# A change to a kernel

A Trainium2 kernel in raw Bass for eight cores. Each change is traced through the code before it is run; then its result is given, and at the end why.

## The inputs

From the reference program:

~~~python
kernel_name = 'mk_seq_postln_d1_jaxref_1024_c28d5e'
def setup_inputs(seed: int = 0):
    np.random.seed(seed)
    _w = jnp.asarray
    def _L0_attn_setup():
        import jax, jax.numpy as jnp
        import numpy as np
        DIM = 1024
        B, S = (4, 4096)
        key = jax.random.key(seed)
        ks = jax.random.split(key, 8)
        scale = 1.0 / np.sqrt(DIM)
        x = jax.random.normal(ks[0], (B, S, DIM), dtype=jnp.float32)
        Wk = jax.random.normal(ks[1], (DIM, DIM), dtype=jnp.float32) * scale
        Wv = jax.random.normal(ks[2], (DIM, DIM), dtype=jnp.float32) * scale
        Wr = jax.random.normal(ks[3], (DIM, DIM), dtype=jnp.float32) * scale
        Wo = jax.random.normal(ks[4], (DIM, DIM), dtype=jnp.float32) * scale
        time_decay = jax.random.normal(ks[5], (DIM,), dtype=jnp.float32) * 0.01 - 5.0
        time_first = jax.random.normal(ks[6], (DIM,), dtype=jnp.float32) * 0.01
        return {'x': x, 'Wk': Wk, 'Wv': Wv, 'Wr': Wr, 'Wo': Wo, 'time_decay': time_decay, 'time_first': time_first}
    _L0_attn_in = _L0_attn_setup()
    def _L0_ffn_setup():
        import jax, jax.numpy as jnp
        import numpy as np
        IN_F = 1024
        OUT_F = 1024
        N_EXPERTS = 8
        TOP_K = 2
        key = jax.random.key(seed)
        ks = jax.random.split(key, 5)
        scale_in = 1.0 / np.sqrt(IN_F)
        x = jax.random.normal(ks[0], (4, 2048, IN_F), dtype=jnp.float32)
        W_experts = jax.random.uniform(ks[1], (N_EXPERTS, OUT_F, IN_F), jnp.float32, -scale_in, scale_in)
        b_experts = jax.random.uniform(ks[2], (N_EXPERTS, OUT_F), jnp.float32, -scale_in, scale_in)
        W_router = jax.random.uniform(ks[3], (N_EXPERTS, IN_F), jnp.float32, -scale_in, scale_in)
        b_router = jax.random.uniform(ks[4], (N_EXPERTS,), jnp.float32, -scale_in, scale_in)
        return {'x': x, 'W_experts': W_experts, 'b_experts': b_experts, 'W_router': W_router, 'b_router': b_router}
    _L0_ffn_in = _L0_ffn_setup()
    _d = {
        "L0_attn_x": _L0_attn_in["x"],
        "L0_attn_Wk": _L0_attn_in["Wk"],
        "L0_attn_Wv": _L0_attn_in["Wv"],
        "L0_attn_Wr": _L0_attn_in["Wr"],
        "L0_attn_Wo": _L0_attn_in["Wo"],
        "L0_attn_time_decay": _L0_attn_in["time_decay"],
        "L0_attn_time_first": _L0_attn_in["time_first"],
        "L0_ffn_W_experts": _L0_ffn_in["W_experts"],
        "L0_ffn_b_experts": _L0_ffn_in["b_experts"],
        "L0_ffn_W_router": _L0_ffn_in["W_router"],
        "L0_ffn_b_router": _L0_ffn_in["b_router"],
    }
    _x0 = _d["L0_attn_x"]
    _d["L0_attn_x"] = jax.random.normal(jax.random.fold_in(jax.random.key(seed), 1), (8, 2048, 1024), dtype=_x0.dtype)
    del _x0
    return _d
~~~

## The kernel

This version passes the check below. Parts that the changes do not touch are left out, as marked.

~~~python
import numpy as np
import concourse.bass as bass
import concourse.mybir as mybir
from concourse.bass_utils import run_bass_kernel_spmd
from contextlib import ExitStack
F32 = mybir.dt.float32
BF16 = mybir.dt.bfloat16
I32 = mybir.dt.int32
AF = mybir.ActivationFunctionType
ALU = mybir.AluOpType
AX = mybir.AxisListType
T = 2048
D = 1024
DC = 8
NE = 8
NCH = 4
TT = 16
TA = 10
TB = TT - TA
# ... lines 20 to 25 stand in the diff
    nc = bass.Bass("TRN2", target_bir_lowering=False)
    xh = nc.dram_tensor("xh", [NCH, 4, 128, 1024], F32, kind="ExternalInput").ap()
    xt = nc.dram_tensor("xt", [T, D], F32, kind="ExternalInput").ap()
    wp = nc.dram_tensor("wp", [DC, 3, 128, 1024], F32, kind="ExternalInput").ap()
    wo = nc.dram_tensor("wo", [D, D], F32, kind="ExternalInput").ap()
    we = nc.dram_tensor("we", [NE, D, D], F32, kind="ExternalInput").ap()
    wrt = nc.dram_tensor("wrt", [128, DC * NE], F32, kind="ExternalInput").ap()
# ... lines 33 to 36 left out
    out = nc.dram_tensor("out", [T, D], F32, kind="ExternalOutput").ap()
    xs_d = nc.dram_tensor("xs_d", [NT * 128, D], BF16).ap()
    ys_d = nc.dram_tensor("ys_d", [NT * 128, D], BF16).ap()
    with ExitStack() as outer:
        def osb(name, shape, dt=F32, st=outer):
# ... lines 42 to 47 stand in the diff
        low_q = osb("low_q", [128, 128], BF16)
        sum_q = osb("sum_q", [128, 128], BF16)
        one24 = osb("one24", [128, 24], BF16)
        wrt_sb = osb("wrt_sb", [128, DC * NE], BF16)
        brt_sb = osb("brt_sb", [128, NE])
# ... lines 53 to 58 left out
        eidx = osb("eidx", [128, NE])
        kthr = osb("kthr", [128, 32])
        jidx = osb("jidx", [128, NT])
# ... lines 62 to 74 stand in the diff
        ohA, ohB = osb("ohA", [128, 16 * TA]), osb("ohB", [128, 16 * TB])
        rca, rcb = osb("rca", [128, 8 * TA]), osb("rcb", [128, 8 * TA])
        rcc = osb("rcc", [128, 16 * TA])
        rcd = osb("rcd", [128, 8 * TB])
        selb = osb("selb", [128, 8 * TA], BF16)
        incb = osb("incb", [128, 8 * TA], BF16)
        mx1, mx2 = osb("mx1", [128, TT]), osb("mx2", [128, TT])
# ... lines 82 to 87 left out
        te = osb("te", [1, NT], I32)
        slot = osb("slot", [128, 2 * TT], I32)
        gate = osb("gate", [128, 2 * TT])
        den = osb("den", [128, TT])
        gdA, gdB = osb("gdA", [128, 8 * TA], BF16), osb("gdB", [128, 8 * TB], BF16)
        with ExitStack() as ph0:
            iota_c = osb("iota_c", [128, 128], I32, ph0)
# ... lines 95 to 125 stand in the diff
        d_x = [None] + [sem(f"d_x{c}") for c in range(1, NCH)]
        d_w = [sem(f"d_w{i}") for i in range(24)]
        d_we = [sem(f"d_we{e}") for e in range(NE)]
        d_xr = [sem(f"d_xr{i}") for i in range(3)]
        d_zero = sem("d_zero")
# ... lines 131 to 139 stand in the diff
        pe_v, pe_k, pe_r = sem("pe_v"), sem("pe_k"), sem("pe_r")
# ... lines 141 to 150 stand in the diff
        def xcol(c, dc):
            o = 7 * 1024 + dc % 2 * 512
            return W[c % 2 * 4 + dc // 2][:, o:o + 512]
        def wcol(ec, kind, dc):
            n = ec * 3 + kind
# ... lines 156 to 162 stand in the diff
        def _(g):
            def xpiece(c, i, s):
# ... lines 165 to 169 left out
            def expert(e, dcs=range(DC)):
                for dc in dcs:
                    g.dma_start(out=W[dc][:, e * 1024:(e + 1) * 1024],
                                in_=we[e, dc * 128:(dc + 1) * 128, :]).then_inc(d_we[e], 16)
# ... lines 174 to 190 left out
            g.dma_start(out=wob[:].rearrange("p (dc o) -> p dc o", dc=DC),
                        in_=wo.rearrange("(dc p) o -> p dc o", p=128)).then_inc(d_wo, 16)
            g.dma_start(out=wrt_sb[:], in_=wrt[:, :]).then_inc(d_wrt, 16)
            g.wait_ge(pe_r, 8)
# ... lines 195 to 198 left out
            g.wait_ge(pe_r, 16)
            for i in range(4):
                xpiece(3, i, d_x[3])
            expert(2)
            expert(3)
            def scatter(tiles, s):
                for t in tiles:
                    for k in range(2):
                        g.indirect_dma_start(
# ... lines 208 to 250 stand in the diff
            def unit(c, ec, kinds=(0, 1, 2)):
                u = c * DC + ec
                for kind in kinds:
                    done = (pe_v, pe_k, pe_r)[kind]
                    n = 3 * u + kind
                    if c == 0:
                        t.wait_ge(d_w[ec * 3 + kind], 16)
                    if c and ec == 0 and kind == 0:
                        t.wait_ge(d_x[c], 64)
                    if n >= 4:
                        t.wait_ge((v_ev, kv_done, th_ev)[(n - 4) % 3], (n - 4) // 3 + 1)
                    for dc in range(DC):
                        if n == 0 and dc % 2 == 0:
                            t.wait_ge(d_x0[dc // 2], 16)
                        ins = t.matmul(psP[n % 4][:, :], wcol(ec, kind, dc), xcol(c, dc),
                                       start=(dc == 0), stop=(dc == DC - 1))
# ... lines 267 to 284 stand in the diff
                        ins = t.matmul(ps[:, h * 512:(h + 1) * 512],
                                       X1[:, i * 1024 + dc * 128:i * 1024 + (dc + 1) * 128],
# ... lines 287 to 330 stand in the diff
                        t.wait_ge(d_we[e], 16 * DC)
                    t.wait_ge(te_done, 1)
                if j == EARLY:
# ... lines 334 to 348 stand in the diff
                for v in (col, col + 512):
                    for dc in range(DC):
                        t.free_register(t.to_reg(v * 2 + (W0 + dc * 16384)))
                    t.free_register(t.to_reg(v * 2))
                t.free_register(t.to_reg(col + 512))
# ... lines 354 to 362 stand in the diff
                    src = (bass.AP(gdA, i, [[8 * TA, 128], [TA, 8]]) if i < TA
                           else bass.AP(gdB, i - TA, [[8 * TB, 128], [TB, 8]]))
                    ins = t.transpose(psT[0:8, k * 128:(k + 1) * 128], src, ident[:])
                ins.then_inc(pe_gt, 1)
            def bias(i):
                t.wait_ge(gT_ev, i // 8 + 1)
                if i == 0:
                    t.wait_ge(d_bex, 16)
                    t.wait_ge(slot_done, 2)
                else:
                    t.wait_ge(bia_done, i)
                for h, ps in ((0, psB), (1, psR)):
                    ins = t.matmul(ps[:, :], gT[:, i % 8 * 128:(i % 8 + 1) * 128], bexb[:, h * 512:(h + 1) * 512],
# ... lines 376 to 481 stand in the diff
            nstep = 0
            def step(ins):
                nonlocal nstep
                nstep += 1
                ins.then_inc(dve_step, 1)
                v.wait_ge(dve_step, nstep)
            def ts(o, i, s1, op0, s2=None, op1=None):
                if op1 is None:
                    return v.tensor_scalar(out=o, in0=i, scalar1=s1, scalar2=None, op0=op0)
                return v.tensor_scalar(out=o, in0=i, scalar1=s1, scalar2=s2, op0=op0, op1=op1)
            def tt(o, a, b, op):
                return v.tensor_tensor(out=o, in0=a, in1=b, op=op)
            def unit(c, ec):
# ... lines 495 to 497 left out
                v.wait_ge(pe_k, u + 1)
                if u:
                    v.wait_ge(attn_done, u)
                tt(kv[:], psP[(3 * u + 1) % 4][:, :], vb[b][:], ALU.mult).then_inc(kv_done, 1)
# ... lines 502 to 509 left out
                if c < NCH - 1:
                    v.tensor_copy(out=carry[:, ec:ec + 1], in_=st[:, 512:513])
                step(v.scalar_tensor_tensor(out=kv[:], in0=kv[:], scalar=eucol[:, ec:ec + 1],
                                            in1=st[:, 0:512], op0=ALU.mult, op1=ALU.add))
                v.wait_ge(th_ev, u + 1)
                v.scalar_tensor_tensor(
                    out=bass.AP(X1, c * 4096 + ec * 128, [[TT * 1024, 128], [1024, 4], [1, 128]]),
# ... lines 517 to 537 stand in the diff
                    return bass.AP(buf, o, [[buf.shape[1], 128], [nt, 8], [1, nt]])
                def te_(buf, o=0):
                    return bass.AP(buf, o, [[buf.shape[1], 128], [1, nt], [nt, 8]])
                def per_tile(buf):
                    return bass.AP(buf, grp * TA, [[buf.shape[1], 128], [0, 8], [1, nt]])
# ... lines 543 to 555 left out
            def top2(grp):
# ... lines 557 to 572 left out
                v.tensor_tensor_scan(out=incb[:, 0:n], data0=(segA, segB)[grp][:, 0:n], data1=selb[:, 0:n],
                                     initial=0.0, op0=ALU.mult, op1=ALU.add).then_inc(sel_done, 1)
            def slots(grp):
                nt, et, te_, per_tile, per_exp = views(grp)
# ... lines 577 to 583 stand in the diff
                    step(tt(cmpb[:, 0:256].rearrange("p (e k) -> p e k", e=8), cnt,
                            bass.AP(kthr, 0, [[32, 128], [0, 8], [1, 32]]), ALU.is_ge))
                    step(v.reduce_sum(out=bass.AP(segs, 0, [[32, 128], [1, 8], [24, 2]]),
                                      in_=cmpb[:, 0:256].rearrange("p (e g k) -> p e g k", e=8, g=2), axis=AX.X))
# ... lines 588 to 593 left out
                    src, lim, beg = rk, per_exp(segs), per_exp(cbeg)
                else:
# ... lines 596 to 607 left out
                    src, lim, beg = et(rcd), per_exp(segs, 24), per_exp(tsm)
# ... lines 609 to 613 left out
                ts(bass.AP(slot, grp * TA, [[2 * TT, 128], [TT, 2], [1, nt]]), both, 128.0,
                   ALU.mult).then_inc(slot_done, 1)
# ... lines 616 to 629 left out
                ts(te[:, js], tec[:, js], 1024.0, ALU.mult).then_inc(te_done, 1)
            def gates(grp):
                nt, et, te_, per_tile, per_exp = views(grp)
                lg, gd = ((lgA, gdA), (lgB, gdB))[grp]
                t0 = grp * TA
                own = slice(t0, t0 + nt)
                n = nt * 8
                tt(et(rca), et(lg), per_tile(mx1), ALU.subtract).then_inc(dl_done, 1)
                v.wait_ge(ex_done, grp + 1)
                step(v.reduce_sum(out=den[:, own], in_=te_(rcb), axis=AX.X))
                step(v.reciprocal(out=den[:, own], in_=den[:, own]))
                step(tt(et(rcb), et(rcb), per_tile(den), ALU.mult))
                both = pairs(grp, rcb)
                v.tensor_copy(out=bass.AP(gate, t0, [[2 * TT, 128], [TT, 2], [1, nt]]), in_=both)
                tt(gd[:, 0:n], rcc[:, 0:n], rcc[:, n:2 * n], ALU.add).then_inc(gate_done, 1)
            def bias(i):
                v.wait_ge(pe_bia, i + 1)
                if i == 0:
                    v.wait_ge(d_scA, 16 * 2 * TA)
                for h, ps in ((0, psB), (1, psR)):
                    o = i * 1024 + h * 512
# ... lines 651 to 671 stand in the diff
                ins.then_inc(dg_done, 1)
            v.memset(sum_q[:], 1.0 / 128)
            v.memset(one24[:], 1.0)
            v.memset(eps[:], EPS)
            v.memset(segA[:], 1.0)
            v.memset(segB[:], 1.0)
            v.memset(X1[:, 15 * 1024:16 * 1024], 0.0).then_inc(zero_done, 1)
# ... lines 679 to 684 left out
            ts(low_q[:], iota_c[:], 0.0, ALU.is_le, -1.0 / 128, ALU.mult).then_inc(consts_done, 1)
# ... lines 686 to 694 left out
            v.wait_ge(d_zero, 16)
            norm(8)
            norm(9)
            for ec in range(DC):
                unit(3, ec)
# ... lines 700 to 727 stand in the diff
            def step(ins):
                nonlocal nstep
                nstep += 1
                ins.then_inc(act_step, 1)
                s.wait_ge(act_step, nstep)
            s.preload_act_table_set("exp_and_others")
# ... lines 734 to 738 left out
            s.wait_ge(consts_done, 1)
            def vcopy(c, ec):
                u = c * DC + ec
                s.wait_ge(pe_v, u + 1)
                if u >= 2:
                    s.wait_ge(kv_done, u - 1)
                s.activation(out=vb[u % 2][:], in_=psP[3 * u % 4][:, :], func=AF.Copy,
                             scale=0.5).then_inc(v_ev, 1)
            def rgate(c, ec):
                u = c * DC + ec
                s.wait_ge(pe_r, u + 1)
                if u >= 2:
# ... lines 751 to 793 stand in the diff
                s.wait_ge(dl_done, grp + 1)
                s.activation(out=rcb[:, 0:n], in_=rca[:, 0:n], func=AF.Exp).then_inc(ex_done, 1)
            def gtc(b):
                s.wait_ge(pe_gt, b + 1)
                s.copy(out=gT[:], in_=psT[0:8, :]).then_inc(gT_ev, 1)
# ... lines 799 to 886 stand in the diff
                    sy.wait_ge(d_scA, 16 * 2 * TA)
# ... lines 888 to 904 stand in the diff
           L0_attn_time_decay, L0_attn_time_first,
           L0_ffn_W_experts, L0_ffn_b_experts, L0_ffn_W_router, L0_ffn_b_router):
    global _NC_CACHE
    B = L0_attn_x.shape[0]
    assert L0_attn_x.shape == (8, T, D)
# ... lines 910 to 935 left out
~~~

## The check

Each version is built for the chip and then run in the instruction-level simulator with its race detector on. The run must end, and the outputs must be finite and agree with the reference within bounds. A version can fail by a data race, a semaphore race, a deadlock, NaN or inf, wrong values, a read of memory that it has not written, or a refusal by the build. The simulator fills memory that was never written with NaN and refuses most reads of bytes that still belong to an earlier tile.

## Change 1, to the kernel above

~~~diff
--- before.py
+++ after.py
@@ -20,6 +20,7 @@
 EARLY = 13
 NT = 39
 ATILES = 27
+TD = 8
 EPS = 1e-5
 W0 = 16512
 def build_nc():
@@ -42,6 +43,9 @@
             return st.enter_context(nc.sbuf_tensor(name, shape, dt))
         def sem(name):
             return outer.enter_context(nc.semaphore(name))
+        with ExitStack() as end:
+            zt = [osb(f"zt{i}", [128, 1024], F32, end) for i in range(TT - TD)]
+            gt = [[osb(f"gt{i}_{k}", [128, 1024], BF16, end) for k in range(2)] for i in range(TB)]
         W = [osb(f"W{dc}", [128, NE * 1024], BF16) for dc in range(DC)]
         X1 = osb("X1", [128, TT * 1024], BF16)
         ident = osb("ident", [128, 128], BF16)
@@ -62,13 +66,12 @@
         segA = osb("segA", [128, 8 * TA], BF16)
         segB = osb("segB", [128, 8 * TB], BF16)
         bns = osb("bns", [128, 24])
-        mv = osb("mv", [128, 4])
+        mv1, mv2 = osb("mv1", [128, 2 * TT]), osb("mv2", [128, 2 * TT])
         rs1 = osb("rs1", [128, TT])
         nm1 = osb("nm1", [128, TT])
         rs2 = osb("rs2", [128, TT])
         nm2 = osb("nm2", [128, TT])
-        var1, neg1 = osb("var1", [128, TT]), osb("neg1", [128, TT])
-        var2, neg2 = osb("var2", [128, TT]), osb("neg2", [128, TT])
+        neg1, neg2 = osb("neg1", [128, TT]), osb("neg2", [128, TT])
         lnv = osb("lnv", [128, 2 * TT])
         eps = osb("eps", [128, 1])
         lgA, lgB = osb("lgA", [128, 8 * TA]), osb("lgB", [128, 8 * TB])
@@ -95,31 +98,35 @@
             cmpA = osb("cmpA", [128, 32 * 8], BF16, ph0)
         ph1 = outer.enter_context(ExitStack())
         kv = osb("kv", [128, 512], F32, ph1)
-        st = osb("st", [128, 513], F32, ph1)
         vb = [osb(f"vb{i}", [128, 512], BF16, ph1) for i in range(2)]
         th = [osb(f"th{i}", [128, 512], F32, ph1) for i in range(2)]
+        st = osb("st", [128, 513], F32, ph1)
         xr = [osb(f"xr{i}", [128, 1024], F32, ph1) for i in range(3)]
         x1T = osb("x1T", [128, 1024], BF16, ph1)
         wob = osb("wob", [128, DC * 1024], BF16, ph1)
         ph1.close()
-        xs = [osb(f"xs{i}", [128, 1024], BF16) for i in range(3)]
         xsT = [osb(f"xsT{i}", [128, 1024], BF16) for i in range(2)]
+        with ExitStack() as ph3:
+            x1Tb = [osb(f"x1Tb{i}", [128, 1024], BF16, ph3) for i in range(2)]
+        gT = osb("gT", [NE, 1024], BF16)
+        bexb = osb("bexb", [NE, D], BF16)
+        xsT.append(osb("xsT2", [128, 1024], BF16))
         yb = [osb(f"yb{i}", [128, 1024], BF16) for i in range(3)]
-        g1b = [osb(f"g1b{i}", [128, 1024], BF16) for i in range(2)]
-        g2b = [osb(f"g2b{i}", [128, 1024], BF16) for i in range(2)]
-        bexb = osb("bexb", [NE, D], BF16)
-        gT = osb("gT", [NE, 1024], BF16)
+        g1b = [osb(f"g1b{i}", [128, 1024], BF16) for i in range(3)]
+        g2b = [osb(f"g2b{i}", [128, 1024], BF16) for i in range(3)]
         with ExitStack() as ph2:
             cmpB = osb("cmpB", [128, 26 * 24], BF16, ph2)
         z = [osb(f"z{i}", [128, 1024]) for i in range(3)]
+        def x1T_of(i):
+            return x1Tb[i - 13] if i in (13, 14) else x1T
         psR = outer.enter_context(nc.psum_tensor("psR", [128, 512], F32))
+        psY = outer.enter_context(nc.psum_tensor("psY", [128, 1024], F32))
         with ExitStack() as q1:
             psT = q1.enter_context(nc.psum_tensor("psT", [128, 1024], BF16))
-            psY = q1.enter_context(nc.psum_tensor("psY", [128, 1024], F32))
-            psP = [q1.enter_context(nc.psum_tensor(f"psP{i}", [128, 512], F32)) for i in range(4)]
         psB = outer.enter_context(nc.psum_tensor("psB", [128, 512], F32))
-        psX = [outer.enter_context(nc.psum_tensor(f"psX{i}", [128, 1024], BF16)) for i in range(2)]
-        pr = [outer.enter_context(nc.psum_tensor(f"pr{i}", [128, 1024], F32)) for i in range(2)]
+        with ExitStack() as q2:
+            psP = [q2.enter_context(nc.psum_tensor(f"psP{i}", [128, 512], F32)) for i in range(4)]
+        pr = [outer.enter_context(nc.psum_tensor(f"pr{i}", [128, 1024], F32)) for i in range(2)] + [psY]
         d_small = sem("d_small")
         d_wrt, d_bex, d_wo = sem("d_wrt"), sem("d_bex"), sem("d_wo")
         d_x0 = [sem(f"d_x0_{i}") for i in range(4)]
@@ -131,9 +138,12 @@
         d_scA, d_scB = sem("d_scA"), sem("d_scB")
         d_xs = [sem(f"d_xs{i}") for i in range(3)]
         d_ys = [sem(f"d_ys{i}") for i in range(3)]
-        d_g1 = [sem(f"d_g1_{i}") for i in range(2)]
-        d_g2 = [sem(f"d_g2_{i}") for i in range(2)]
+        d_g1 = [sem(f"d_g1_{i}") for i in range(3)]
+        d_g2 = [sem(f"d_g2_{i}") for i in range(3)]
+        d_gt = [sem(f"d_gt{i}") for i in range(TB)]
+        d_x1T = sem("d_x1T")
         d_out = [sem(f"d_out{i}") for i in range(3)]
+        d_outt = sem("d_outt")
         zero_done = sem("zero_done")
         iota_done, consts_done = sem("iota_done"), sem("consts_done")
         lam_done, decay_done = sem("lam_done"), sem("decay_done")
@@ -141,10 +151,10 @@
         v_ev, kv_done, th_ev, attn_done = sem("v_ev"), sem("kv_done"), sem("th_ev"), sem("attn_done")
         dve_step, act_step = sem("dve_step"), sem("act_step")
         pe_y, y_done, ln_done, x1_done = sem("pe_y"), sem("y_done"), sem("ln_done"), sem("x1_done")
-        pe_tp, x1T_ev, pe_rt = sem("pe_tp"), sem("x1T_ev"), sem("pe_rt")
+        pe_rt = sem("pe_rt")
         sel_done, pe_rank, slot_done, te_done = sem("sel_done"), sem("pe_rank"), sem("slot_done"), sem("te_done")
         dl_done, ex_done, gate_done = sem("dl_done"), sem("ex_done"), sem("gate_done")
-        pe_ft, xsT_ev, pe_fm, yb_ev = sem("pe_ft"), sem("xsT_ev"), sem("pe_fm"), sem("yb_ev")
+        pe_fm, yb_ev = sem("pe_fm"), sem("yb_ev")
         pe_gt, gT_ev, pe_bia, bia_done = sem("pe_gt"), sem("gT_ev"), sem("pe_bia"), sem("bia_done")
         dg_done, pe_sum = sem("dg_done"), sem("pe_sum")
         z1_done, z_done, ln2_done, o_done = sem("z1_done"), sem("z_done"), sem("ln2_done"), sem("o_done")
@@ -156,7 +166,7 @@
             o = (4 + n // 8) * 1024 + dc * 128
             return W[n % 8][:, o:o + 128]
         def dcol_of(i, k):
-            o = (i - TA) * 1024 + k * 128
+            o = ((i - TD) * 2 + k) * 128
             return X1[:, o:o + 128]
         block = outer.enter_context(nc.Block())
         @block.gpsimd
@@ -208,43 +218,44 @@
                             out=xs_d,
                             out_offset=bass.IndirectOffsetOnAxis(ap=slot[:, k * TT + t:k * TT + t + 1], axis=0),
                             in_=X1[:, t * 1024:(t + 1) * 1024], in_offset=None).then_inc(s, 16)
+            def over_block(n):
+                g.wait_ge((pe_v, pe_k, pe_r)[n % 3], 24 + n // 3 + 1)
+                expert(4 + n // 8, (n % 8,))
             g.wait_ge(pe_r, 24)
             expert(7, range(4))
-            g.wait_ge(pe_k, 27)
-            expert(4)
+            for n in range(15):
+                over_block(n)
             g.wait_ge(d_zero, 16)
             g.wait_ge(slot_done, 1)
             g.wait_ge(x1_done, TA)
             scatter(range(0, 4), d_scA)
-            g.wait_ge(pe_v, 30)
-            expert(5)
-            scatter(range(4, 7), d_scA)
-            g.wait_ge(pe_k, 31)
-            expert(6, range(4))
-            scatter(range(7, TA), d_scA)
+            for n in range(15, 24):
+                over_block(n)
             g.wait_ge(pe_r, 32)
-            expert(6, range(4, 8))
             expert(7, range(4, 8))
+            scatter(range(4, TA), d_scA)
             g.wait_ge(slot_done, 2)
             g.wait_ge(x1_done, TT)
             scatter(range(TA, TT), d_scB)
+            g.wait_ge(pe_rt, TT)
             g.dma_start(out=bexb[:], in_=bex[:, :]).then_inc(d_bex, 16)
-            for t in range(TT):
-                if t == 0:
-                    for i in range(3):
-                        g.wait_ge(d_ys[i], 16 * len(range(i, ATILES, 3)))
-                if t == TA:
-                    for i in range(3):
-                        g.wait_ge(d_ys[i], 16 * len(range(i, NT, 3)))
-                if t - 2 >= TA:
-                    g.wait_ge(pe_sum, t - 1 - TA)
-                elif t >= 2:
-                    g.wait_ge(z_done, t - 1)
-                for k, (dst, s) in enumerate(((g1b, d_g1), (g2b, d_g2))):
-                    g.indirect_dma_start(
-                        out=dst[t % 2][:], out_offset=None, in_=ys_d[0:(ATILES if t < TA else NT) * 128, :],
-                        in_offset=bass.IndirectOffsetOnAxis(ap=slot[:, k * TT + t:k * TT + t + 1], axis=0)
-                    ).then_inc(s[t % 2], 16)
+            def gather(t, k, dst, s):
+                g.indirect_dma_start(
+                    out=dst[:], out_offset=None, in_=ys_d[0:(ATILES if t < TA else NT) * 128, :],
+                    in_offset=bass.IndirectOffsetOnAxis(ap=slot[:, k * TT + t:k * TT + t + 1], axis=0)
+                ).then_inc(s, 16)
+            for i in range(3):
+                g.wait_ge(d_ys[i], 16 * len(range(i, ATILES, 3)))
+            for t in range(TA):
+                if t >= 3:
+                    g.wait_ge(z_done, t - 2)
+                gather(t, 0, g1b[t % 3], d_g1[t % 3])
+                gather(t, 1, g2b[t % 3], d_g2[t % 3])
+            for i in range(3):
+                g.wait_ge(d_ys[i], 16 * len(range(i, NT, 3)))
+            for t in range(TA, TT):
+                gather(t, 0, gt[t - TA][0], d_gt[t - TA])
+                gather(t, 1, gt[t - TA][1], d_gt[t - TA])
         @block.tensor
         def _(t):
             te_reg = t.alloc_register("te_reg")
@@ -267,18 +278,15 @@
                     ins.then_inc(done, 1)
             def omm(i):
                 c = i // 4
-                ps = psY if i < 13 else pr[(i - 13) % 2]
+                ps = pr[i - 13] if i in (13, 14) else psY
                 if i == 0:
                     t.wait_ge(d_wo, 16)
-                if i < 13:
-                    if i:
-                        t.wait_ge(y_done, i)
-                elif i < 15:
+                if i in (13, 14):
                     t.wait_ge(v_ev, 32)
                     t.wait_ge(kv_done, 32)
                     t.wait_ge(th_ev, 32)
-                else:
-                    t.wait_ge(y_done, 14)
+                elif i:
+                    t.wait_ge(y_done, min(i, 13))
                 for dc in range(DC):
                     t.wait_ge(attn_done, c * DC + dc + 1)
                     for h in range(2):
@@ -287,44 +295,25 @@
                                        wob[:, dc * 1024 + h * 512:dc * 1024 + (h + 1) * 512],
                                        start=(dc == 0), stop=(dc == DC - 1))
                 ins.then_inc(pe_y, 1)
-            def otr(i):
-                t.wait_ge(x1_done, i + 1)
-                if i == 0:
-                    t.wait_ge(consts_done, 1)
-                else:
-                    t.wait_ge(x1T_ev, i)
-                for dc in range(DC):
-                    ins = t.transpose(psT[:, dc * 128:(dc + 1) * 128],
-                                      X1[:, i * 1024 + dc * 128:i * 1024 + (dc + 1) * 128], ident[:])
-                ins.then_inc(pe_tp, 1)
             def ort(i):
-                t.wait_ge(x1T_ev, i + 1)
+                t.wait_ge(d_x1T, 16 * (i + 1))
                 if i == 0:
                     t.wait_ge(d_wrt, 16)
                 if i == TA:
                     t.wait_ge(slot_done, 1)
                 for dc in range(DC):
-                    ins = t.matmul(psR[:, i * 8:(i + 1) * 8], x1T[:, dc * 128:(dc + 1) * 128],
+                    ins = t.matmul(psR[:, i * 8:(i + 1) * 8], x1T_of(i)[:, dc * 128:(dc + 1) * 128],
                                    wrt_sb[:, dc * 8:(dc + 1) * 8], start=(dc == 0), stop=(dc == DC - 1))
                 ins.then_inc(pe_rt, 1)
             def rank(grp):
                 nt = (TA, TB)[grp]
                 n, o = nt * 8, 128
                 t.wait_ge(sel_done, grp + 1)
+                t.wait_ge(consts_done, 1)
                 t.matmul(psR[:, o:o + n], low_q[:], selb[:, 0:n], start=True, stop=False)
                 t.matmul(psR[:, o:o + n], sum_q[:], incb[:, 0:n], start=False, stop=True)
                 t.matmul(psR[:, 256:264], sum_q[:], bass.AP(incb, nt - 1, [[8 * TA, 128], [nt, 8]]),
                          start=True, stop=True).then_inc(pe_rank, 1)
-            def ftr(j):
-                t.wait_ge(d_xs[j % 3], 16 * (j // 3 + 1))
-                if j < 2:
-                    t.wait_ge(y_done, 13)
-                else:
-                    t.wait_ge(xsT_ev, j - 1)
-                for dc in range(DC):
-                    ins = t.transpose(psX[j % 2][:, dc * 128:(dc + 1) * 128],
-                                      xs[j % 3][:, dc * 128:(dc + 1) * 128], ident[:])
-                ins.then_inc(pe_ft, 1)
             def fmm(j):
                 if j == 0:
                     for e in range(NE):
@@ -334,15 +323,15 @@
                     t.wait_ge(te_done, 2)
                 t.load(te_reg, te[0:1, j:j + 1])
                 col = t.snap(te_reg, min_val=0, max_val=7 * 1024)
-                t.wait_ge(xsT_ev, j + 1)
-                if j < 2:
-                    t.wait_ge(y_done, 15 + j)
+                t.wait_ge(d_xs[j % 3], 16 * (j // 3 + 1))
+                if j < 3:
+                    t.wait_ge(y_done, 14 + j)
                 else:
-                    t.wait_ge(yb_ev, j - 1)
-                ps = pr[(j + 1) % 2]
+                    t.wait_ge(yb_ev, j - 2)
+                ps = pr[j % 3]
                 for dc in range(DC):
                     for h in range(2):
-                        ins = t.matmul(ps[:, h * 512:(h + 1) * 512], xsT[j % 2][:, dc * 128:(dc + 1) * 128],
+                        ins = t.matmul(ps[:, h * 512:(h + 1) * 512], xsT[j % 3][:, dc * 128:(dc + 1) * 128],
                                        W[dc][:, bass.ds(col + 512 if h else col, 512)],
                                        start=(dc == 0), stop=(dc == DC - 1))
                 ins.then_inc(pe_fm, 1)
@@ -354,9 +343,7 @@
                 t.free_register(t.to_reg(col))
             def gtr(b):
                 t.wait_ge(gate_done, b + 1)
-                if b == 0:
-                    t.wait_ge(x1T_ev, TT)
-                else:
+                if b:
                     t.wait_ge(bia_done, 8)
                 for k in range(8):
                     i = b * 8 + k
@@ -376,106 +363,69 @@
                                    start=True, stop=True)
                 ins.then_inc(pe_bia, 1)
             def total(i):
-                t.wait_ge(dg_done, i - TA + 1)
+                n = i - TD
+                t.wait_ge(dg_done, n + 1)
                 t.wait_ge(gT_ev, 2)
-                if i < TA + 2:
-                    t.wait_ge(yb_ev, NT - 1 + i - TA)
+                if n < 3:
+                    t.wait_ge(yb_ev, NT - 2 + n)
                 else:
-                    t.wait_ge(o_done, i - 1)
-                ps = pr[i % 2]
+                    t.wait_ge(o_done, i - 2)
+                ps = pr[n % 3]
                 for h in range(2):
                     hs = slice(h * 512, (h + 1) * 512)
                     t.matmul(ps[:, hs], ident[:], X1[:, i * 1024 + h * 512:i * 1024 + (h + 1) * 512],
                              start=True, stop=False)
                     t.matmul(ps[:, hs], gT[:, i % 8 * 128:(i % 8 + 1) * 128], bexb[:, hs], start=False, stop=False)
-                t.wait_ge(d_g1[i % 2], 16 * (i // 2 + 1))
-                for h in range(2):
-                    hs = slice(h * 512, (h + 1) * 512)
-                    t.matmul(ps[:, hs], dcol_of(i, 0), g1b[i % 2][:, hs], start=False, stop=False)
-                t.wait_ge(d_g2[i % 2], 16 * (i // 2 + 1))
-                for h in range(2):
-                    hs = slice(h * 512, (h + 1) * 512)
-                    ins = t.matmul(ps[:, hs], dcol_of(i, 1), g2b[i % 2][:, hs], start=False, stop=True)
+                if i < TA:
+                    t.wait_ge(d_g1[i % 3], 16 * (i // 3 + 1))
+                    t.wait_ge(d_g2[i % 3], 16 * (i // 3 + 1))
+                    rows = (g1b[i % 3], g2b[i % 3])
+                else:
+                    t.wait_ge(d_gt[i - TA], 32)
+                    rows = gt[i - TA]
+                for k in range(2):
+                    for h in range(2):
+                        hs = slice(h * 512, (h + 1) * 512)
+                        ins = t.matmul(ps[:, hs], dcol_of(i, k), rows[k][:, hs], start=False, stop=(k == 1))
                 ins.then_inc(pe_sum, 1)
             for ec in range(DC):
                 unit(0, ec)
-            for ec in range(DC):
-                unit(1, ec)
-                if ec % 2:
-                    i = ec // 2
-                    if i >= 2:
-                        ort(i - 2)
-                    if i >= 1:
-                        otr(i - 1)
-                    omm(i)
-            unit(2, 0)
-            ort(2)
-            otr(3)
-            unit(2, 1)
-            ort(3)
-            omm(4)
-            for ec in range(2, DC):
-                unit(2, ec)
-                if ec % 2:
-                    i = 4 + ec // 2
-                    if i >= 6:
-                        ort(i - 2)
-                    otr(i - 1)
-                    omm(i)
-            ort(6)
+            for c in (1, 2):
+                for ec in range(DC):
+                    unit(c, ec)
+                    if ec % 2:
+                        i = c * 4 - 4 + ec // 2
+                        omm(i)
+                        if i:
+                            ort(i - 1)
             omm(8)
             omm(9)
-            unit(3, 0, (0,))
-            otr(7)
-            unit(3, 0, (1, 2))
+            unit(3, 0)
             ort(7)
-            otr(8)
             unit(3, 1)
             ort(8)
-            otr(9)
             unit(3, 2)
             ort(9)
             unit(3, 3)
+            unit(3, 4)
             rank(0)
-            unit(3, 4)
-            omm(10)
-            unit(3, 5)
-            omm(11)
-            unit(3, 6)
-            otr(10)
-            unit(3, 7)
-            ort(10)
-            otr(11)
-            omm(12)
-            ort(11)
-            omm(13)
-            otr(12)
-            omm(14)
-            ort(12)
-            otr(13)
-            omm(15)
-            ort(13)
-            otr(14)
-            ftr(0)
-            ftr(1)
+            for ec in range(5, DC):
+                unit(3, ec)
+            for i in range(10, 16):
+                omm(i)
+                if i >= 13:
+                    ort(i - 3)
             for j in range(NT):
                 fmm(j)
-                if j == 0:
-                    ort(14)
-                    otr(15)
-                if j == 1:
-                    ort(15)
+                if j < 3:
+                    ort(13 + j)
                 if j == 4:
                     rank(1)
-                if j in (11, 20):
-                    gtr((j - 11) // 9)
-                if 12 <= j < 20:
+                if j in (11, 21):
+                    gtr((j - 11) // 10)
+                if 12 <= j < 12 + TD:
                     bias(j - 12)
-                if 21 <= j < 21 + TA - 8:
-                    bias(j - 13)
-                if j + 2 < NT:
-                    ftr(j + 2)
-            for i in range(TA, TT):
+            for i in range(TD, TT):
                 total(i)
         @block.vector
         def _(v):
@@ -517,21 +467,20 @@
                     in0=th[b][:].rearrange("p (i t) -> p i t", i=4), scalar=1.0,
                     in1=kv[:].rearrange("p (i t) -> p i t", i=4),
                     op0=ALU.add, op1=ALU.mult).then_inc(attn_done, 1)
-            def moments(src, k, var, neg, done):
+            def moments(src, k, mv, neg, done):
                 b = k % 2
                 v.bn_stats(out=bns[:, b * 12:b * 12 + 6], in_=src[:, 0:512])
                 step(v.bn_stats(out=bns[:, b * 12 + 6:b * 12 + 12], in_=src[:, 512:1024]))
-                step(v.bn_aggr(out=mv[:, b * 2:b * 2 + 2], in_=bns[:, b * 12:b * 12 + 12]))
-                v.tensor_copy(out=var[:, k:k + 1], in_=mv[:, b * 2 + 1:b * 2 + 2])
-                ts(neg[:, k:k + 1], mv[:, b * 2:b * 2 + 1], -1.0, ALU.mult).then_inc(done, 1)
+                step(v.bn_aggr(out=mv[:, 2 * k:2 * k + 2], in_=bns[:, b * 12:b * 12 + 12]))
+                ts(neg[:, k:k + 1], mv[:, 2 * k:2 * k + 1], -1.0, ALU.mult).then_inc(done, 1)
             def norm(i):
-                ps = psY if i < 13 else pr[(i - 13) % 2]
+                ps = pr[i - 13] if i in (13, 14) else psY
                 y = xr[i % 3]
                 v.wait_ge(pe_y, i + 1)
                 v.wait_ge(d_xr[i % 3], 16 * (i // 3 + 1))
                 tt(y[:], ps[:, :], y[:], ALU.add).then_inc(y_done, 1)
                 v.wait_ge(y_done, i + 1)
-                moments(y, i, var1, neg1, ln_done)
+                moments(y, i, mv1, neg1, ln_done)
             def views(grp):
                 nt = (TA, TB)[grp]
                 def et(buf, o=0):
@@ -577,7 +526,7 @@
                 n = nt * 8
                 cmpb = (cmpA, cmpB)[grp]
                 v.wait_ge(pe_rank, grp + 1)
-                v.wait_ge(attn_done, (28, 32)[grp])
+                v.wait_ge(attn_done, (29, 32)[grp])
                 rk = bass.AP(psR, 128, [[512, 128], [nt, 8], [1, nt]])
                 cnt = bass.AP(psR, 256, [[512, 128], [1, 8], [0, 32]])
                 if grp == 0:
@@ -651,21 +600,21 @@
                     ins = tt(X1[:, o:o + 512], ps[:, :], X1[:, o:o + 512], ALU.add)
                 ins.then_inc(bia_done, 1)
             def combine(i):
-                zt = z[i % 3]
+                zi = z[i % 3]
                 if i >= 3:
                     v.wait_ge(d_out[i % 3], 16 * (i // 3))
                 if i == 0:
-                    v.wait_ge(bia_done, TA)
-                v.wait_ge(d_g1[i % 2], 16 * (i // 2 + 1))
-                v.scalar_tensor_tensor(out=zt[:], in0=g1b[i % 2][:], scalar=gate[:, i:i + 1],
+                    v.wait_ge(bia_done, TD)
+                v.wait_ge(d_g1[i % 3], 16 * (i // 3 + 1))
+                v.scalar_tensor_tensor(out=zi[:], in0=g1b[i % 3][:], scalar=gate[:, i:i + 1],
                                        in1=X1[:, i * 1024:(i + 1) * 1024],
                                        op0=ALU.mult, op1=ALU.add).then_inc(z1_done, 1)
                 v.wait_ge(z1_done, i + 1)
-                v.wait_ge(d_g2[i % 2], 16 * (i // 2 + 1))
-                v.scalar_tensor_tensor(out=zt[:], in0=g2b[i % 2][:], scalar=gate[:, TT + i:TT + i + 1], in1=zt[:],
+                v.wait_ge(d_g2[i % 3], 16 * (i // 3 + 1))
+                v.scalar_tensor_tensor(out=zi[:], in0=g2b[i % 3][:], scalar=gate[:, TT + i:TT + i + 1], in1=zi[:],
                                        op0=ALU.mult, op1=ALU.add).then_inc(z_done, 1)
                 v.wait_ge(z_done, i + 1)
-                moments(zt, i, var2, neg2, ln2_done)
+                moments(zi, i, mv2, neg2, ln2_done)
             def diagonals(i):
                 for k in range(2):
                     ins = ts(dcol_of(i, k), ident[:], gate[:, k * TT + i:k * TT + i + 1], ALU.mult)
@@ -700,28 +649,25 @@
                 if ec == 2:
                     v.wait_ge(pe_rt, TA)
                     top2(0)
-                if ec == 3:
+                if ec == 4:
                     slots(0)
-                if ec == 4:
-                    norm(10)
-                if ec == 5:
-                    norm(11)
-            for i in range(12, 16):
+            for i in range(10, 16):
                 norm(i)
-            gates(0)
             v.wait_ge(pe_rt, TT)
             top2(1)
             slots(1)
+            gates(0)
             gates(1)
-            for i in range(TA):
+            for i in range(TD):
                 bias(i)
-            for i in range(TA):
+            for i in range(TD):
                 combine(i)
-            for i in range(TA, TT):
-                diagonals(i)
-            for i in range(TA, TT):
-                v.wait_ge(pe_sum, i - TA + 1)
-                moments(pr[i % 2], i, var2, neg2, ln2_done)
+                if i == 3:
+                    for k in range(TD, TT):
+                        diagonals(k)
+            for i in range(TD, TT):
+                v.wait_ge(pe_sum, i - TD + 1)
+                moments(pr[(i - TD) % 3], i, mv2, neg2, ln2_done)
         @block.scalar
         def _(s):
             nstep = 0
@@ -751,43 +697,33 @@
                     s.wait_ge(attn_done, u - 1)
                 s.activation(out=th[u % 2][:], in_=psP[(3 * u + 2) % 4][:, :], func=AF.Tanh,
                              scale=0.5).then_inc(th_ev, 1)
-            def scale_shift(i, var, neg, rs, nm, lc):
-                step(s.activation(out=lnv[:, lc + i:lc + i + 1], in_=var[:, i:i + 1], func=AF.Ln, bias=eps[:, 0:1]))
+            def scale_shift(i, mv, neg, rs, nm, lc):
+                step(s.activation(out=lnv[:, lc + i:lc + i + 1], in_=mv[:, 2 * i + 1:2 * i + 2], func=AF.Ln, bias=eps[:, 0:1]))
                 step(s.activation(out=rs[:, i:i + 1], in_=lnv[:, lc + i:lc + i + 1], func=AF.Exp, scale=-0.5))
                 step(s.activation(out=nm[:, i:i + 1], in_=neg[:, i:i + 1], func=AF.Identity, scale=rs[:, i:i + 1]))
             def apply(i):
                 s.wait_ge(ln_done, i + 1)
-                scale_shift(i, var1, neg1, rs1, nm1, 0)
+                scale_shift(i, mv1, neg1, rs1, nm1, 0)
                 s.activation(out=X1[:, i * 1024:(i + 1) * 1024], in_=xr[i % 3][:], func=AF.Identity,
                              scale=rs1[:, i:i + 1], bias=nm1[:, i:i + 1]).then_inc(x1_done, 1)
-            def x1t(i):
-                s.wait_ge(pe_tp, i + 1)
-                if i:
-                    s.wait_ge(pe_rt, i)
-                s.copy(out=x1T[:], in_=psT[:, :]).then_inc(x1T_ev, 1)
-            def xst(j):
-                s.wait_ge(pe_ft, j + 1)
-                if j >= 2:
-                    s.wait_ge(pe_fm, j - 1)
-                else:
-                    s.wait_ge(attn_done, 32)
-                s.copy(out=xsT[j % 2][:], in_=psX[j % 2][:, :]).then_inc(xsT_ev, 1)
             def ysb(j):
                 s.wait_ge(pe_fm, j + 1)
+                if j == 0:
+                    s.wait_ge(x1_done, TT)
                 if j >= 3:
                     s.wait_ge(d_ys[j % 3], 16 * (j // 3))
-                s.copy(out=yb[j % 3][:], in_=pr[(j + 1) % 2][:, :]).then_inc(yb_ev, 1)
+                s.copy(out=yb[j % 3][:], in_=pr[j % 3][:, :]).then_inc(yb_ev, 1)
             def store(i):
                 s.wait_ge(o_done, i + 1)
                 s.dma_start(out=out[i * 128:(i + 1) * 128, :], in_=z[i % 3][:]).then_inc(d_out[i % 3], 16)
             def final(i):
                 s.wait_ge(ln2_done, i + 1)
-                scale_shift(i, var2, neg2, rs2, nm2, TT)
-                if i >= TA:
-                    s.wait_ge(d_out[i % 3], 16 * (i // 3))
-                s.activation(out=z[i % 3][:], in_=z[i % 3][:] if i < TA else pr[i % 2][:, :], func=AF.Identity,
+                scale_shift(i, mv2, neg2, rs2, nm2, TT)
+                dst = z[i % 3] if i < TD else zt[i - TD]
+                src = z[i % 3] if i < TD else pr[(i - TD) % 3]
+                s.activation(out=dst[:], in_=src[:, :], func=AF.Identity,
                              scale=rs2[:, i:i + 1], bias=nm2[:, i:i + 1]).then_inc(o_done, 1)
-                if i:
+                if 1 <= i <= TD:
                     store(i - 1)
             def ex(grp):
                 n = (TA, TB)[grp] * 8
@@ -799,88 +735,62 @@
             for ec in range(DC):
                 vcopy(0, ec)
                 rgate(0, ec)
+            def applied(*tiles):
+                s.preload_act_table_set("natural_log_exp_and_others")
+                for i in tiles:
+                    apply(i)
+                s.preload_act_table_set("exp_and_others")
             for ec in range(DC):
                 vcopy(1, ec)
-                if ec in (4, 6):
-                    x1t(ec // 2 - 2)
                 if ec in (2, 4, 6):
-                    s.preload_act_table_set("natural_log_exp_and_others")
-                    apply(ec // 2 - 1)
-                    s.preload_act_table_set("exp_and_others")
+                    applied(ec // 2 - 1)
+                if ec == 5:
+                    s.wait_ge(zero_done, 1)
+                    s.dma_start(out=xs_d[EARLY * 128:NT * 128, :].rearrange("(j p) d -> p j d", p=128),
+                                in_=bass.AP(X1, 15 * 1024, [[TT * 1024, 128], [0, NT - EARLY], [1, 1024]])
+                                ).then_inc(d_zero, 16)
                 rgate(1, ec)
-            s.wait_ge(zero_done, 1)
-            s.dma_start(out=xs_d[EARLY * 128:NT * 128, :].rearrange("(j p) d -> p j d", p=128),
-                        in_=bass.AP(X1, 15 * 1024, [[TT * 1024, 128], [0, NT - EARLY], [1, 1024]])
-                        ).then_inc(d_zero, 16)
             for ec in range(DC):
                 vcopy(2, ec)
-                if ec in (0, 1):
-                    x1t(2 + ec)
-                if ec in (4, 6):
-                    x1t(2 + ec // 2)
                 if ec % 2 == 0:
-                    s.preload_act_table_set("natural_log_exp_and_others")
-                    apply(3 + ec // 2)
-                    s.preload_act_table_set("exp_and_others")
+                    applied(3 + ec // 2)
                 rgate(2, ec)
-            x1t(6)
-            s.preload_act_table_set("natural_log_exp_and_others")
-            apply(7)
-            apply(8)
+            applied(7, 8)
             vcopy(3, 0)
-            x1t(7)
-            apply(9)
-            s.preload_act_table_set("exp_and_others")
+            applied(9)
             rgate(3, 0)
             for ec in range(1, DC):
                 vcopy(3, ec)
-                if ec in (1, 2):
-                    x1t(7 + ec)
-                if ec in (5, 6):
-                    s.preload_act_table_set("natural_log_exp_and_others")
-                    apply(5 + ec)
-                    s.preload_act_table_set("exp_and_others")
-                if ec == 7:
-                    x1t(10)
                 rgate(3, ec)
-            x1t(11)
             s.preload_act_table_set("natural_log_exp_and_others")
-            apply(12)
-            apply(13)
-            x1t(12)
-            apply(14)
-            x1t(13)
-            apply(15)
-            x1t(14)
-            xst(0)
-            xst(1)
+            for i in range(10, 16):
+                apply(i)
             nf = 0
             for j in range(NT):
                 ysb(j)
-                if j == 0:
-                    x1t(15)
+                if j == 7:
                     ex(0)
-                if j == 8:
                     ex(1)
-                if j in (11, 20):
-                    gtc((j - 11) // 9)
-                if j + 2 < NT:
-                    xst(j + 2)
-                if j in (31, 32, 33, 35, 36, 37):
+                if j in (11, 21):
+                    gtc((j - 11) // 10)
+                if j in (31, 32, 33, 35, 36, 38):
                     final(nf)
                     nf += 1
             for i in range(nf, TT):
                 final(i)
-            store(TT - 1)
         @block.sync
         def _(sy):
             sy.dma_start(out=td_sb[:], in_=td[:, :]).then_inc(d_small, 16)
             sy.dma_start(out=tf_sb[:], in_=tf[:, :]).then_inc(d_small, 16)
             sy.dma_start(out=brt_sb[:], in_=brt[:, :]).then_inc(d_small, 16)
-            for i in range(TT):
-                if i >= 3:
-                    sy.wait_ge(x1_done, i - 2)
-                sy.dma_start(out=xr[i % 3][:], in_=xt[i * 128:(i + 1) * 128, :]).then_inc(d_xr[i % 3], 16)
+            def turn(i):
+                sy.wait_ge(x1_done, i + 1)
+                if i in (13, 14):
+                    sy.wait_ge(attn_done, 32)
+                elif i:
+                    sy.wait_ge(pe_rt, min(i, 13))
+                sy.dma_start_transpose(out=x1T_of(i)[:].rearrange("p (dc n) -> p dc n", dc=DC),
+                                       in_=X1[:, i * 1024:(i + 1) * 1024]).then_inc(d_x1T, 16)
             def load(j):
                 if j == 0:
                     sy.wait_ge(attn_done, 32)
@@ -888,17 +798,31 @@
                 if j == EARLY:
                     sy.wait_ge(d_scB, 16 * 2 * TB)
                 if j >= 3:
-                    sy.wait_ge(pe_ft, j - 2)
-                sy.dma_start(out=xs[j % 3][:], in_=xs_d[j * 128:(j + 1) * 128, :]).then_inc(d_xs[j % 3], 16)
+                    sy.wait_ge(pe_fm, j - 2)
+                sy.dma_start_transpose(out=xsT[j % 3][:].rearrange("p (dc n) -> p dc n", dc=DC),
+                                       in_=xs_d[j * 128:(j + 1) * 128, :]).then_inc(d_xs[j % 3], 16)
+            for i in range(TT):
+                if i >= 3:
+                    sy.wait_ge(x1_done, i - 2)
+                sy.dma_start(out=xr[i % 3][:], in_=xt[i * 128:(i + 1) * 128, :]).then_inc(d_xr[i % 3], 16)
+                if i >= 3:
+                    turn(i - 3)
+            turn(13)
             for j in range(3):
                 load(j)
+            turn(14)
+            turn(15)
             for j in range(NT):
                 sy.wait_ge(yb_ev, j + 1)
                 sy.dma_start(out=ys_d[j * 128:(j + 1) * 128, :], in_=yb[j % 3][:]).then_inc(d_ys[j % 3], 16)
                 if j + 3 < NT:
                     load(j + 3)
+            for i in range(TD, TT):
+                sy.wait_ge(o_done, i + 1)
+                sy.dma_start(out=out[i * 128:(i + 1) * 128, :], in_=zt[i - TD][:]).then_inc(d_outt, 16)
             for i in range(3):
-                sy.wait_ge(d_out[i], 16 * len(range(i, TT, 3)))
+                sy.wait_ge(d_out[i], 16 * len(range(i, TD, 3)))
+            sy.wait_ge(d_outt, 16 * (TT - TD))
     return nc
 _NC_CACHE = None
 def kernel(L0_attn_x, L0_attn_Wk, L0_attn_Wv, L0_attn_Wr, L0_attn_Wo,
~~~

### Trace

1. The hunks, in order.
   - `TD = 8` is new. `zt` (8×4096 B) and `gt` (12×2048 B) are opened and closed before `W`.
   - `mv` becomes `mv1` and `mv2`; `var1` and `var2` go.
   - The ph1 order changes (`st` after `th`). `x1Tb` lies in ph3, `gT`, `bexb` and `xsT2` follow, and `g1b` and `g2b` get three slots.
   - PSUM: `psY` is kept and becomes `pr[2]`, `psB` lies over `psT`, `pr[0..1]` lie over `psP`, and `psX` goes.
   - Semaphores: `d_gt`, `d_x1T` and `d_outt` are new; `pe_tp`, `x1T_ev`, `pe_ft` and `xsT_ev` go.
   - gpsimd: `over_block`, new scatter places, gathers into `gt`.
   - PE: `otr` and `ftr` go, `ort` waits on `d_x1T`, `fmm` rotates three banks pairs, `total` starts at tile 8.
   - DVE: order of `gates`, `diagonals` at combine 3, `TD` bounds.
   - ACT: copies go, the zero DMA moves, `final` writes `zt`.
   - SP: `turn` and `load` become DMA transposes.

2. PSUM. `psR` takes bank 0, `psY` 1-2, `psT` 3 then `psB` 3, `psP` 4-7 then `pr[0..1]` 4-7: eight banks. Does `fmm` start on a live bank? `fmm(0)` waits `y_done` 14, `fmm(1)` 15, `fmm(2)` 16, matching the users omm(13), omm(14), omm(15). `fmm(j)` waits `yb_ev` j-2, so `ysb(j-3)` has read it. `total(8)` waits `yb_ev` 37 (last user j=36), 9 waits 38, 10 waits 39, and 11 waits `o_done` 9, which is final(8). `psT` and `psB`: gtr(1) waits `bia_done` 8, and bias(0) waits `gT_ev` 1. All closed by those waits.

3. SBUF overlays from the ph1 base. kv 0-2048, vb 2048-4096, th 4096-8192, st 8192-10244, then xr, x1T and wob to about 40992. After it: xsT0-1 0-4096, x1Tb 4096-8192, gT and bexb 4096-8192, xsT2 8192-10240, yb to 16384, g1b to 22528, g2b to 28672, z to 40960. load(0) and turn(13) wait `attn_done` 32, which frees kv, vb, th and st. `ysb(0)` waits `x1_done` 16, which frees xr. bexb and the gathers follow `pe_rt` 16, which frees x1Tb, x1T and wob. gT is written after `pe_gt` 1, which PE issues after ort(15). The region ends where the old one did (40960), so growth is about 112 B of columns; it does not threaten the space.

4. `zt` and `gt` over W0 to half of W3. The `gt` gathers follow all `d_ys` for 39 tiles, hence every `fmm`. final(8) follows `ysb(38)`, which waits `pe_fm` 39. Both come after the last read of W.

5. Diagonals go to X1 columns 0 to 2047, tiles 0 and 1. They are written after combine(3), so combine 0 and 1 have ended (`z_done` waited), and bias(0) waited `d_scA` 320, so the scatters have read those tiles. `total` waits `dg_done`. Clean.

6. Order and deadlock. PE issues ort(9) after unit(3,2), DVE top2(0) waits `pe_rt` 10 after unit(3,2), rank(0) follows unit(3,4), and slots(0) follows DVE unit(3,4) with `attn_done` 29. No cycle. ort(13) stands after fmm(0), and fmm(0) needs load(0), which follows turn(13) on SP; turn(14) and turn(15) follow loads that wait only on `attn_done` and `d_scA`. At j=13 load waits `d_scB`, which needs slots(1), which needs rank(1) at j=4. ex(0) and ex(1) at j=7 wait gates after slots(1): reachable. combine(3) needs store(0), issued at final(1). It advances.

7. DMA transpose legality: bf16, into SBUF, 128 partitions, issued from SP. The Trainium skill (DMA page) demands HWDGE, a 2-byte dtype and an SBUF destination. All transposes come from one SP stream, so the two-stream corruption does not arise. In `turn`, out[p, dc, n] from X1[n, dc·128+p] is the layout that `ort` uses.

8. `d_xs[j % 3]`: load(j) waits `pe_fm` j-2, and `fmm(j-3)` had waited that slot's earlier count. So only one DMA per semaphore is in flight.

9. `d_x1T` is one semaphore for sixteen transposes. `ort(i)` waits `d_x1T` at 16·(i+1). Question: can two turns be in flight at once? For i = 1 to 12, `sy.wait_ge(pe_rt, min(i, 13))` means ort(i-1) has finished and so has met its wait. turn(5) waits `pe_rt` 5, so `d_x1T` is 80 and has been consumed. Single flight.

10. For i = 13 the branch is `if i in (13, 14): sy.wait_ge(attn_done, 32)`, with no `pe_rt`. turn(12) is issued once `x1_done` ≥ 13 and `pe_rt` ≥ 12; turn(13) then waits `x1_done` 14 and `attn_done` 32. Does `x1_done` 14 imply that turn(12) is complete? It comes from apply(13), from norm(13), from omm(13). PE's order is omm(13), ort(10), omm(14), ort(11), omm(15), ort(12): omm(13) precedes ort(12) and depends on no turn(12). ACT and DVE work on 13 waits on no `d_x1T` either. So turn(12) and turn(13) may both be in flight.

11. Then `ort(12)` waits `d_x1T` ≥ 208. The count stands at 192; turn(12) adds 16 and turn(13) adds 16, in unit steps per SDMA engine. Eight from each make 208 while neither is whole. The Trainium skill (DMA page) says that two DMAs sharing one semaphore can pass such a wait before the first has landed, and that completion is not FIFO per issuing engine. Being on one SP queue therefore does not close it.

12. The same holds for turn(14), whose waits are `x1_done` 15 and `attn_done` 32. Between it and turn(13) stand only load(0..2), which wait `attn_done` and `d_scA`. turn(15) waits `pe_rt` 13, which leaves turn(13) and turn(14) unconsumed. ort(14) at 240 can be met by turn(15)'s increments. Other rotating semaphores (`d_xs`, `d_xr`, `d_g1`) are split by slot; batch ones (`d_gt`, `d_outt`, `d_we`) are waited only at their totals. `d_x1T` is waited at intermediate counts.

13. gates(0) after slots(1): it recomputes rca and rcb from lgA and mx1. ex(1) waits `dl_done` 2, after gates(0)'s steps. Hidden `pairs` lines are left unjudged.

14. Forecast: memory overlays, banks and order close. The fault is the shared `d_x1T`: turns 12, 13, 14 and 15 have no order against the waits at 208 and 224. The missing order is in the printed waits on any schedule, so a semaphore race is expected. The remaining doubt is whether the detector orders same-queue DMAs.

Verdict before the run: it fails with a semaphore race (chance of passing: 27 in 100).

### Result

The version failed with a semaphore race.

~~~text
SemaphoreRace: PE (I-1745) waits for semaphore $167 d_x1T >= 208, which can be met by SP (I-5886) (incremented it to 208) and also by SP (I-5889) (incremented it to 224): on hardware the wait may pass after either.
~~~

## Trying a fix

Steps 9 to 12 found it: `ort(12)` is the PE wait for `d_x1T` >= 208; the two SP increments, to 208 and 224, are `turn(12)` and `turn(13)`. A repair has to count unordered transposes apart; one semaphore per destination does so, keeps their overlap, and mends `ort(14)` at 240 too.

~~~diff
--- before.py
+++ after.py
@@ -142,5 +142,7 @@
         d_g2 = [sem(f"d_g2_{i}") for i in range(3)]
         d_gt = [sem(f"d_gt{i}") for i in range(TB)]
-        d_x1T = sem("d_x1T")
+        d_x1T = [sem(f"d_x1T{i}") for i in range(3)]
+        def x1T_landed(i):
+            return (d_x1T[i - 12], 16) if i in (13, 14) else (d_x1T[0], 16 * min(i + 1, 14))
         d_out = [sem(f"d_out{i}") for i in range(3)]
         d_outt = sem("d_outt")
@@ -297,5 +299,5 @@
                 ins.then_inc(pe_y, 1)
             def ort(i):
-                t.wait_ge(d_x1T, 16 * (i + 1))
+                t.wait_ge(*x1T_landed(i))
                 if i == 0:
                     t.wait_ge(d_wrt, 16)
@@ -791,5 +793,5 @@
                     sy.wait_ge(pe_rt, min(i, 13))
                 sy.dma_start_transpose(out=x1T_of(i)[:].rearrange("p (dc n) -> p dc n", dc=DC),
-                                       in_=X1[:, i * 1024:(i + 1) * 1024]).then_inc(d_x1T, 16)
+                                       in_=X1[:, i * 1024:(i + 1) * 1024]).then_inc(x1T_landed(i)[0], 16)
             def load(j):
                 if j == 0:
~~~

Tiles 13 and 14 each count to 16 alone. On the first semaphore, turns 1 to 12 follow the preceding `ort` through `pe_rt`, and `turn(15)` follows `ort(12)` through `pe_rt` 13, so its wait is 224 after fourteen transposes. No wait moves, so no new deadlock is expected. Two more semaphores should fit in 256. The main risk is a fault hidden behind this one, in the reordered gates or overlays whose code is partly left out. Chance of passing: 75 in 100.

The patched version passed the check.

The pass confirms that `d_x1T` was the fault and that no other stopped this version. The patch cures it: of any two transposes on one semaphore, the later is issued after the wait for the earlier. Counting apart was not the only repair, as "has to" said: `turn(13)` and `turn(14)` could instead wait for `pe_rt` 13 and 14, and `turn(15)` for 15, which would give up overlap. All three hunks form one change. It moves no wait and gives up no overlap, only two more semaphores. The printed lines show no other place to mend. The patched version was not run on a chip.

## Why change 1 failed

The deciding rule is in the Trainium skill (DMA page): each SDMA engine adds its share to a DMA's semaphore when that share lands, so DMAs in flight together can fill a count before the first is whole. An increment beyond the count is harmless when it is ordered after the wait or after the increments that the wait counted.

Before the change `x1T` was filled by ACT's `s.copy(out=x1T[:], in_=psT[:, :])`, a compute instruction that adds one to `x1T_ev` at its end and is issued after `s.wait_ge(pe_rt, i)`. No partial counts existed there.

By the rule a chip could read a stale `x1T` and route wrongly; this kernel was not run on a chip.

The trace in hindsight. The trace's forecast was right. Steps 9 to 11 decided it: single flight up to turn(12), then no `pe_rt` wait in turn(13), then the wait at 208.

Step 14 has false words: "turns 12, 13, 14 and 15 have no order against the waits at 208 and 224". `turn(15)` waits `pe_rt` 13, so it follows ort(12) and the wait at 208; its open waits are 224 and 240, and 240 is not named.

The second exposure of step 12, 240 met by turn(15), is absent from the patched version: ort(13) and ort(14) each wait for 16 on a semaphore that only their own turn raises. The message settles step 14's doubt: the detector does not take one queue's order as the order of completion. Step 13 left `pairs` unjudged because its lines are not printed.

To carry over. When a change puts a stream of DMAs on one semaphore that is waited at intermediate counts, check at every such wait, special-case branches included, that each DMA beyond its count is issued after that wait or after the DMAs that it counts have completed; one issuing queue does not order their completion.
